# Cross-attention scores contracted per 32-row group of four heads, with a smaller expanded key buffer built by GpSimd alone

A Trainium2 kernel in raw Bass, reviewed for correctness before it was run.

## The reference

~~~python
import numpy as np
import jax
import jax.numpy as jnp
def _softmax(x, axis=-1):
    return jax.nn.softmax(x, axis=axis)
def _gelu(x):
    return jax.nn.gelu(x, approximate=True)
def _silu(x):
    return jax.nn.silu(x)
def _sigmoid(x):
    return jax.nn.sigmoid(x)
def _layernorm(x, axis=-1, eps=1e-05):
    m = jnp.mean(x, axis=axis, keepdims=True)
    v = jnp.var(x, axis=axis, keepdims=True)
    return (x - m) / jnp.sqrt(v + eps)
def _scatter_add(tgt, idx, src, axis=0):
    return tgt.at[idx].add(src)
def _segment_sum(src, seg, n):
    return jax.ops.segment_sum(src, seg, n)
kernel_name = 'mk_decoder_postln_d1_seqx_r8_2612d7'
def setup_inputs(seed: int=0):
    np.random.seed(seed)
    _w = jnp.asarray
    def _rec_inputs():
        import jax
        import jax.numpy as jnp
        _rk = jax.random.key(seed)
        x = -0.0002928 + 1 * jax.random.normal(jax.random.fold_in(_rk, 1), (128, 64, 128), jnp.float32)
        _lenS = 64 - jax.random.randint(jax.random.fold_in(_rk, 7), (128,), 0, max(1, 64 // 4) + 1, jnp.int32)
        _lenS2 = 64 - jax.random.randint(jax.random.fold_in(_rk, 8), (128,), 0, max(1, 64 // 4) + 1, jnp.int32)
        _ctx_1024P = jax.random.normal(jax.random.fold_in(_rk, 11), (128, 16, 128), jnp.float32)
        _ctx_1024c = jax.random.dirichlet(jax.random.fold_in(_rk, 511), 0.3 * jnp.ones((16,), jnp.float32), (128, 64))
        _ctx_1024t = jnp.einsum('bsk,bkd->bsd', _ctx_1024c, _ctx_1024P)
        _ctx_1024t = _ctx_1024t * jax.lax.rsqrt(jnp.mean(jnp.square(_ctx_1024t)) + 1e-12) * 0.953939
        ctx_1024 = -1.39393e-06 + 0.999914 * (_ctx_1024t + 0.3 * jax.random.normal(jax.random.fold_in(_rk, 611), (128, 64, 128), jnp.float32))
        _validS = jnp.arange(64)[None, :] < _lenS[:, None]
        _validS2 = jnp.arange(64)[None, :] < _lenS2[:, None]
        _causal = jnp.tril(jnp.ones((64, 64), dtype=bool))
        mask_BxS2_ik0 = jnp.where(jnp.broadcast_to(_validS2[:, :], (128, 64)), 0, 1).astype(jnp.int32)
        return (x, ctx_1024, mask_BxS2_ik0)
    x, ctx_1024, mask_BxS2_ik0 = _rec_inputs()
    def _L0_attn_setup():
        import jax, jax.numpy as jnp
        import numpy as np
        D_MODEL, N_HEADS, D_FF = (128, 16, 512)
        SCALE = 0.1
        NUM_BITS = 8
        LEVELS = 1 << NUM_BITS
        HALF = LEVELS // 2
        MAX_EXP = 4
        EPS = 1e-05
        def pow2_weight(key, shape, max_exp=MAX_EXP):
            k1, k2 = jax.random.split(key)
            sign = jax.random.randint(k1, shape, -1, 2).astype(jnp.float32)
            e = jax.random.randint(k2, shape, max_exp, max_exp + 4).astype(jnp.float32)
            return sign * jnp.exp2(-e)
        def _layernorm(x, g, b):
            mu = jnp.mean(x, axis=-1, keepdims=True)
            var = jnp.var(x, axis=-1, keepdims=True)
            return (x - mu) * jax.lax.rsqrt(var + EPS) * g + b
        def _lookup_act(x):
            grid = (jnp.arange(LEVELS, dtype=jnp.float32) - HALF) * SCALE
            table = jax.nn.gelu(grid)
            idx = jnp.clip(jnp.round(x / SCALE).astype(jnp.int32) + HALF, 0, LEVELS - 1)
            return table[idx]
        def _linear_attention(x, wq, wk, wv, wo):
            B, S, D = x.shape
            H, Dh = (N_HEADS, D // N_HEADS)
            q = (x @ wq).reshape(B, S, H, Dh)
            k = (x @ wk).reshape(B, S, H, Dh)
            v = (x @ wv).reshape(B, S, H, Dh)
            phi_q = jax.nn.elu(q) + 1.0
            phi_k = jax.nn.elu(k) + 1.0
            kv = jnp.einsum('bshd,bshe->bhde', phi_k, v)
            z = jnp.sum(phi_k, axis=1)
            num = jnp.einsum('bshd,bhde->bshe', phi_q, kv)
            den = jnp.einsum('bshd,bhd->bsh', phi_q, z)[..., None] + 1e-06
            out = (num / den).reshape(B, S, D)
            return out @ wo
        key = jax.random.key(seed)
        ks = jax.random.split(key, 8)
        x = jax.random.normal(ks[0], (4, 256, D_MODEL), dtype=jnp.float32)
        return {'x': x, 'ln1_g': jnp.ones((D_MODEL,), jnp.float32), 'ln1_b': jnp.zeros((D_MODEL,), jnp.float32), 'wq': pow2_weight(ks[1], (D_MODEL, D_MODEL)), 'wk': pow2_weight(ks[2], (D_MODEL, D_MODEL)), 'wv': pow2_weight(ks[3], (D_MODEL, D_MODEL)), 'wo': pow2_weight(ks[4], (D_MODEL, D_MODEL)), 'ln2_g': jnp.ones((D_MODEL,), jnp.float32), 'ln2_b': jnp.zeros((D_MODEL,), jnp.float32), 'w1': pow2_weight(ks[5], (D_MODEL, D_FF)), 'w2': pow2_weight(ks[6], (D_FF, D_MODEL))}
    _L0_attn_all = _L0_attn_setup()
    _L0_attn_in = {k: v for k, v in _L0_attn_all.items() if k in ('ln1_g', 'ln1_b', 'wq', 'wk', 'wv', 'wo', 'ln2_g', 'ln2_b', 'w1', 'w2')}
    del _L0_attn_all
    def _L0_xattn_setup():
        import jax, jax.numpy as jnp
        import numpy as np
        B, S, D, H = (2, 256, 128, 16)
        DK = D // H
        SQRT_DK = DK ** 0.5
        NEG = -1000000000.0
        key = jax.random.key(seed)
        ks = jax.random.split(key, 7)
        scale = 1.0 / np.sqrt(D)
        return {'x': jax.random.normal(ks[0], (B, S, D), jnp.float32), 'encoder_output': jax.random.normal(ks[1], (B, S, D), jnp.float32), 'mask': jax.random.randint(ks[2], (B, S), 0, 2, jnp.int32), 'WQ': jax.random.normal(ks[3], (D, D), jnp.float32) * scale, 'WK': jax.random.normal(ks[4], (D, D), jnp.float32) * scale, 'WV': jax.random.normal(ks[5], (D, D), jnp.float32) * scale, 'WO': jax.random.normal(ks[6], (D, D), jnp.float32) * scale}
    _L0_xattn_all = _L0_xattn_setup()
    _L0_xattn_in = {k: v for k, v in _L0_xattn_all.items() if k in ('WQ', 'WK', 'WV', 'WO')}
    del _L0_xattn_all
    def _L0_ffn_setup():
        import jax, jax.numpy as jnp
        import numpy as np
        E = 8
        K = 2
        D = 128
        B, N = (4, 512)
        DC = 64
        key = jax.random.key(seed)
        ks = jax.random.split(key, 6)
        x = jax.random.normal(ks[0], (B, N, D), jnp.float32)
        cond = jax.random.normal(ks[1], (B, N, DC), jnp.float32)
        mask = jnp.ones((B, N), jnp.float32)
        W_shared = jax.random.normal(ks[2], (D, D), jnp.float32) * 0.02
        W_expert = jax.random.normal(ks[3], (D, D), jnp.float32) * 0.02
        W_gate = jax.random.normal(ks[4], (D, E - 1), jnp.float32) * 0.02
        bias = jnp.zeros((D,), jnp.float32)
        return dict(x=x, cond=cond, mask=mask, W_shared=W_shared, W_expert=W_expert, W_gate=W_gate, bias=bias)
    _L0_ffn_all = _L0_ffn_setup()
    _L0_ffn_in = {k: v for k, v in _L0_ffn_all.items() if k in ('cond', 'mask', 'W_shared', 'W_expert', 'W_gate', 'bias')}
    del _L0_ffn_all
    return {'x': x, 'ctx_1024': ctx_1024, 'mask_BxS2_ik0': mask_BxS2_ik0, 'L0_attn_ln1_g': _L0_attn_in['ln1_g'], 'L0_attn_ln1_b': _L0_attn_in['ln1_b'], 'L0_attn_wq': _L0_attn_in['wq'], 'L0_attn_wk': _L0_attn_in['wk'], 'L0_attn_wv': _L0_attn_in['wv'], 'L0_attn_wo': _L0_attn_in['wo'], 'L0_attn_ln2_g': _L0_attn_in['ln2_g'], 'L0_attn_ln2_b': _L0_attn_in['ln2_b'], 'L0_attn_w1': _L0_attn_in['w1'], 'L0_attn_w2': _L0_attn_in['w2'], 'L0_xattn_WQ': _L0_xattn_in['WQ'], 'L0_xattn_WK': _L0_xattn_in['WK'], 'L0_xattn_WV': _L0_xattn_in['WV'], 'L0_xattn_WO': _L0_xattn_in['WO'], 'L0_ffn_cond': _L0_ffn_in['cond'], 'L0_ffn_mask': _L0_ffn_in['mask'], 'L0_ffn_W_shared': _L0_ffn_in['W_shared'], 'L0_ffn_W_expert': _L0_ffn_in['W_expert'], 'L0_ffn_W_gate': _L0_ffn_in['W_gate'], 'L0_ffn_bias': _L0_ffn_in['bias']}
def reference(x, ctx_1024, mask_BxS2_ik0, L0_attn_ln1_g, L0_attn_ln1_b, L0_attn_wq, L0_attn_wk, L0_attn_wv, L0_attn_wo, L0_attn_ln2_g, L0_attn_ln2_b, L0_attn_w1, L0_attn_w2, L0_xattn_WQ, L0_xattn_WK, L0_xattn_WV, L0_xattn_WO, L0_ffn_cond, L0_ffn_mask, L0_ffn_W_shared, L0_ffn_W_expert, L0_ffn_W_gate, L0_ffn_bias):
    import jax
    import jax.numpy as jnp
    def _L0_attn_ref(x, ln1_g, ln1_b, wq, wk, wv, wo, ln2_g, ln2_b, w1, w2):
        import jax, jax.numpy as jnp
        import numpy as np
        D_MODEL, N_HEADS, D_FF = (128, 16, 512)
        SCALE = 0.1
        NUM_BITS = 8
        LEVELS = 1 << NUM_BITS
        HALF = LEVELS // 2
        MAX_EXP = 4
        EPS = 1e-05
        def pow2_weight(key, shape, max_exp=MAX_EXP):
            k1, k2 = jax.random.split(key)
            sign = jax.random.randint(k1, shape, -1, 2).astype(jnp.float32)
            e = jax.random.randint(k2, shape, max_exp, max_exp + 4).astype(jnp.float32)
            return sign * jnp.exp2(-e)
        def _layernorm(x, g, b):
            mu = jnp.mean(x, axis=-1, keepdims=True)
            var = jnp.var(x, axis=-1, keepdims=True)
            return (x - mu) * jax.lax.rsqrt(var + EPS) * g + b
        def _lookup_act(x):
            grid = (jnp.arange(LEVELS, dtype=jnp.float32) - HALF) * SCALE
            table = jax.nn.gelu(grid)
            idx = jnp.clip(jnp.round(x / SCALE).astype(jnp.int32) + HALF, 0, LEVELS - 1)
            return table[idx]
        def _linear_attention(x, wq, wk, wv, wo):
            B, S, D = x.shape
            H, Dh = (N_HEADS, D // N_HEADS)
            q = (x @ wq).reshape(B, S, H, Dh)
            k = (x @ wk).reshape(B, S, H, Dh)
            v = (x @ wv).reshape(B, S, H, Dh)
            phi_q = jax.nn.elu(q) + 1.0
            phi_k = jax.nn.elu(k) + 1.0
            kv = jnp.einsum('bshd,bshe->bhde', phi_k, v)
            z = jnp.sum(phi_k, axis=1)
            num = jnp.einsum('bshd,bhde->bshe', phi_q, kv)
            den = jnp.einsum('bshd,bhd->bsh', phi_q, z)[..., None] + 1e-06
            out = (num / den).reshape(B, S, D)
            return out @ wo
        x = x + _linear_attention(_layernorm(x, ln1_g, ln1_b), wq, wk, wv, wo)
        h = _layernorm(x, ln2_g, ln2_b)
        x = x + _lookup_act(h @ w1) @ w2
        return x
    def _L0_xattn_ref(x, encoder_output, mask, WQ, WK, WV, WO):
        import jax, jax.numpy as jnp
        import numpy as np
        B, S, D, H = (2, 256, 128, 16)
        DK = D // H
        SQRT_DK = DK ** 0.5
        NEG = -1000000000.0
        b, s, d = x.shape
        q = (x @ WQ).reshape(b, s, H, DK).transpose(0, 2, 1, 3)
        k = (encoder_output @ WK).reshape(b, s, H, DK).transpose(0, 2, 1, 3)
        v = (encoder_output @ WV).reshape(b, s, H, DK).transpose(0, 2, 1, 3)
        scores = jnp.einsum('bhqd,bhkd->bhqk', q, k) / SQRT_DK
        future = jnp.triu(jnp.ones((s, s), jnp.int32), 1)
        m = mask[:, None, :, None] + future[None, None, :, :]
        scores = jnp.where(m != 0, NEG, scores)
        attn = jax.nn.softmax(scores, axis=-1)
        ctx = jnp.einsum('bhqk,bhkd->bqhd', attn, v).reshape(b, s, d)
        return ctx @ WO
    def _L0_ffn_ref(x, cond, mask, W_shared, W_expert, W_gate, bias):
        import jax, jax.numpy as jnp
        import numpy as np
        E = 8
        K = 2
        D = 128
        B, N = (4, 512)
        DC = 64
        b, n, d = x.shape
        T = b * n
        xf = x.reshape(T, d)
        scores = jax.nn.softmax(xf @ W_gate, axis=-1)
        expert_weights, _ = jax.lax.top_k(scores, K)
        expert_weights = expert_weights / expert_weights.sum(-1, keepdims=True)
        expert_indices = (jnp.arange(T * K) % E).reshape(T, K)
        te = expert_indices.reshape(-1)
        w = expert_weights.reshape(-1)
        capacity = K * T // E
        order = jnp.argsort(te, stable=True)
        sorted_e = te[order]
        hist = jnp.bincount(te, length=E)
        starts = jnp.concatenate([jnp.zeros((1,), hist.dtype), jnp.cumsum(hist)[:-1]])
        pos = jnp.arange(T * K) - starts[sorted_e]
        valid = pos < capacity
        dest = jnp.where(valid, sorted_e * capacity + pos, E * capacity)
        tok = order // K
        gathered = jnp.zeros((E * capacity + 1, d), x.dtype).at[dest].set(xf[tok])
        gathered = gathered[:-1]
        y = gathered @ W_expert.T
        contrib = w[order][:, None] * y[jnp.minimum(dest, E * capacity - 1)]
        moe_out = jnp.zeros((T, d), x.dtype).at[tok].add(jnp.where(valid[:, None], contrib, 0.0))
        shared = xf @ W_shared.T
        out = (shared + moe_out + bias).reshape(b, n, d)
        return out
    x = _layernorm(x + _L0_attn_ref(x, L0_attn_ln1_g, L0_attn_ln1_b, L0_attn_wq, L0_attn_wk, L0_attn_wv, L0_attn_wo, L0_attn_ln2_g, L0_attn_ln2_b, L0_attn_w1, L0_attn_w2), axis=-1)
    x = _layernorm(x + _L0_xattn_ref(x, ctx_1024, mask_BxS2_ik0, L0_xattn_WQ, L0_xattn_WK, L0_xattn_WV, L0_xattn_WO), axis=-1)
    x = _layernorm(x + _L0_ffn_ref(x, L0_ffn_cond, L0_ffn_mask, L0_ffn_W_shared, L0_ffn_W_expert, L0_ffn_W_gate, L0_ffn_bias), axis=-1)
    return x
_drawn_inputs = setup_inputs
def setup_inputs(seed=0):
    import zlib
    import numpy as np
    out = dict(_drawn_inputs(seed))
    spreads = {'L0_attn_ln1_g': (1.0, 0.6),
     'L0_attn_ln1_b': (0.0, 0.8),
     'L0_attn_ln2_g': (1.0, 0.6),
     'L0_attn_ln2_b': (0.0, 2.0),
     'L0_ffn_bias': (0.0, 0.1)}
    factors = {'L0_attn_wq': 8.0,
     'L0_attn_wk': 8.0,
     'L0_attn_wv': 6.595,
     'L0_attn_wo': 6.545,
     'L0_ffn_W_gate': 64.0}
    for name, (base, spread) in spreads.items():
        noise = np.random.default_rng([zlib.crc32(name.encode()), seed]).standard_normal(out[name].shape)
        drawn = base * np.exp(spread * noise) if base else spread * noise
        out[name] = jnp.asarray(drawn.astype(out[name].dtype))
    for name, factor in factors.items():
        out[name] = (out[name] * factor).astype(out[name].dtype)
    return out
~~~

## The kernel before

This version passed the check below.

Parts that the change does not touch are left out, as marked.

~~~python
from contextlib import ExitStack
import numpy as np
import concourse.bass as bass
from concourse import mybir
F32 = mybir.dt.float32
BF16 = mybir.dt.bfloat16
I32 = mybir.dt.int32
I8 = mybir.dt.int8
ALU = mybir.AluOpType
ACT = mybir.ActivationFunctionType
AX = mybir.AxisListType
P = 128
B, S, D = 128, 64, 128
H = 16
DH = D // H
FF = 512
NF = FF // P
NT = B * S // P
TG = 4
NG = NT // TG
GW = TG * P
HV = DH + 1
HH = H // 2
FH = D // 2
QB = 4
QW = P // QB
HDMA = 5
ARENA = 2 * HH * GW
KDMA = 2 * HDMA * 16
NE = 7
TOPW = 8
MOE_BANK = [5, 4, 6, 5]
EPS = 1e-5
DEN_EPS = 1e-6
QSTEP = 0.1
NEG = -2.0 ** 32
LOWEST = -3.0e38
def decoder_layer(nc, x, ctx, mask, ln1_g, ln1_b, wq, wk, wv, wo, ln2_g, ln2_b, w1, w2,
                  xq, xk, xv, xo, w_shared_t, w_expert_t, w_gate, bias, out):
    es = ExitStack()
    def sb(name, shape, dt=F32):
        return es.enter_context(nc.sbuf_tensor(name, shape, dt))
    def pb(name, shape, dt=F32):
        return es.enter_context(nc.psum_tensor(name, shape, dt))
    def sem(name):
        return es.enter_context(nc.semaphore(name))
    x_tiles = x.rearrange("(n p) d -> p n d", p=P)
    out_tiles = out.rearrange("(n p) d -> p n d", p=P)
    with es:
        X = sb("X", [P, NT, D])
# ... lines 51 to 57 left out
        w_xk = sb("w_xk", [P, D])
        w_xv = sb("w_xv", [P, D])
        w_xo = sb("w_xo", [P, D])
        w_moe = sb("w_moe", [P, 2 * D + NE])
        affine = sb("affine", [P, 4])
        bias_bc = sb("bias_bc", [P, D])
        mask_i = sb("mask_i", [P, NT], I32)
        row_scale = sb("row_scale", [P, NT])
        row_masked = sb("row_masked", [P, NT])
        ident = sb("ident", [P, P])
        ident_bf = sb("ident_bf", [P, P], BF16)
        head_mask = sb("head_mask", [P, HH, HV])
        half_mask = sb("half_mask", [P, HH])
        causal = sb("causal", [P, HH, S])
        causal_bf = sb("causal_bf", [P, HH * S], BF16)
        minus_half = sb("minus_half", [P, TG])
        minus_one = sb("minus_one", [P, TG])
        stats = sb("stats", [P, TG, 6])
        mv = [sb(f"mv{i}", [P, TG, 2]) for i in range(2)]
        veps = sb("veps", [P, TG])
        rstd = [sb(f"rstd{i}", [P, TG]) for i in range(2)]
        negm = sb("negm", [P, TG])
        offs = [sb(f"offs{i}", [P, TG]) for i in range(2)]
        stats_b = sb("stats_b", [P, TG, 6])
        mv_b = sb("mv_b", [P, TG, 2])
# ... lines 83 to 91 left out
        xn = [sb(f"xn{i}", [P, TG, D]) for i in range(2)]
        hT = [sb(f"hT{i}", [P, GW]) for i in range(2)]
        att = [sb(f"att{i}", [P, TG, D]) for i in range(2)]
        attT = sb("attT", [P, GW])
        proj_sb = [sb(f"proj_sb{i}", [P, TG, D]) for i in range(2)]
        den = sb("den", [P, 2, TG * HH])
        rec = sb("rec", [P, 2, TG * HH])
        lev = [sb(f"lev{f}", [P, GW], I8) for f in range(NF)]
        gel = sb("gel", [P, 2, NF, GW])
        big = gel[:, :, :, :].rearrange("p q f n -> p (q f n)")
        s_late = big[:, 0:1024]
        s_early = [big[:, 1024:2048], sb("s_early1", [P, H * S])[:, :]]
        pT = [big[:, 2048 + 1024 * i:2048 + 1024 * (i + 1)] for i in range(2)]
        cT = [sb(f"cT{i}", [P, GW]) for i in range(2)]
        yT = sb("yT", [P, GW])
        qT = [sb(f"qT{i}", [P, GW]) for i in range(2)]
        k_sb = sb("k_sb", [P, GW])
        v2 = [sb(f"v2{i}", [P, 2 * TG, HH, 2, HV]) for i in range(2)]
        neg_max = [sb(f"neg_max{i}", [P, H]) for i in range(2)]
        y2 = sb("y2", [P, TG, D])
        y2T = sb("y2T", [P, GW])
        moe_out = [sb(f"moe_out{i}", [P, TG, 2 * D + TOPW]) for i in range(2)]
        top = sb("top", [P, TG, TOPW])
        top_e = sb("top_e", [P, TG, TOPW])
        top_z = sb("top_z", [P, TG])
        top_p = sb("top_p", [P, TG, 2])
        top_s = sb("top_s", [P, TG])
        top_w = sb("top_w", [P, TG, 2])
        top_sum = sb("top_sum", [P, TG])
        with ExitStack() as early_memory:
            arena = early_memory.enter_context(nc.sbuf_tensor("arena", [P, ARENA], F32))
        k_exp = [sb(f"k_exp{i}", [P, HH, GW]) for i in range(2)]
        used = 0
        def part(*shape):
            nonlocal used
            size = int(np.prod(shape))
            used += size
            flat = arena[:, used - size:used]
            names = "abc"[:len(shape)]
            if len(shape) == 1:
                return flat
            return flat.rearrange(f"p ({' '.join(names)}) -> p {' '.join(names)}",
                                  **{n: d for n, d in zip(names, shape)})
        expqk = [part(2, GW) for _ in range(2)]
        phi_q = [part(GW) for _ in range(2)]
        phi_k = [part(TG, D) for _ in range(2)]
        v_ext = [part(TG, H * HV) for _ in range(2)]
        kv_m = [part(2, TG, HH * HV) for _ in range(2)]
        pair = [pb(f"pair{i}", [P, 2, 512]) for i in range(4)]
        def bank(i):
            return pair[i // 2][:, i % 2, :]
        w1_loaded, w_loaded = sem("w1_loaded"), sem("w_loaded")
        x_loaded = [sem(f"x_loaded{i}") for i in range(2)]
# ... lines 145 to 147 left out
        passed = {e.engine: sem(f"passed_{n}") for n, e in
                  (("act", nc.scalar), ("dve", nc.vector), ("pool", nc.gpsimd), ("sp", nc.sync))}
        class Norm:
            def __init__(self, name):
# ... lines 152 to 159 left out
        kvsum_done, kvm_ready, num_done = sem("kvsum_done"), sem("kvm_ready"), sem("num_done")
        den_ready, rec_ready, att_ready = sem("den_ready"), sem("rec_ready"), sem("att_ready")
        att_xposed, attT_ready, proj_done = sem("att_xposed"), sem("attT_ready"), sem("proj_done")
        projsb_ready = sem("projsb_ready")
        x1_ready, xs_ready = sem("x1_ready"), sem("xs_ready")
        h2_xposed, h2T_ready = sem("h2_xposed"), sem("h2T_ready")
        up_done, gel_ready = sem("up_done"), sem("gel_ready")
        lev_even, lev_odd = sem("lev_even"), sem("lev_odd")
        down_done, ysum_ready = sem("down_done"), sem("ysum_ready")
        y_xposed, yT_ready = sem("y_xposed"), sem("yT_ready")
        xq_done, xk_done, q_ready, k_ready = (sem(n) for n in
            ("xq_done", "xk_done", "q_ready", "k_ready"))
        zeroed = sem("zeroed")
        kexp_ready = sem("kexp_ready")
        kexp_loaded = [sem(f"kexp_loaded{i}") for i in range(2)]
        xv_done, v2_ready = sem("xv_done"), sem("v2_ready")
        s_done, max_ready, sub_ready, exp_ready = (sem(n) for n in
            ("s_done", "max_ready", "sub_ready", "exp_ready"))
        p_xposed, pT_ready, pv_done = sem("p_xposed"), sem("pT_ready"), sem("pv_done")
        future_ready = sem("future_ready")
        xrec_ready, xatt_ready, xatt_xposed, xattT_ready = (sem(n) for n in
            ("xrec_ready", "xatt_ready", "xatt_xposed", "xattT_ready"))
        xproj_done, y1_ready, y2_xposed, y2T_ready, bias_ready = (sem(n) for n in
            ("xproj_done", "y1_ready", "y2_xposed", "y2T_ready", "bias_ready"))
        moe_done, moe_ready = sem("moe_done"), sem("moe_ready")
        top_ready, topd_ready, tope_ready, gate_step, osum_ready = (sem(n) for n in
            ("top_ready", "topd_ready", "tope_ready", "gate_step", "osum_ready"))
        block = es.enter_context(nc.Block())
        def after(eng, semaphore, count):
            if not isinstance(count, int) or count > 0:
                eng.wait_ge(semaphore, count)
        def apart(eng):
            eng.sem_inc(passed[eng.engine])
        def early(s):
            return isinstance(s, int) and s < 0
        def second_norm(g):
            return NG <= g < NG + 2
        def pipeline(eng, step, first=-1, last=NG):
            for s in range(first, last + 1):
                step(s, s % 2)
        def exists(g):
            return not isinstance(g, int) or 0 <= g < NG
        def up_bank(s, f):
            return (6, 7, 2, 3)[f] if s == 0 else 2 + f
        def first_bank(g, usual):
            return 1 if g == 0 else usual
        def shifted(n, half):
            return 3 * (n // 2) + (3 if n % 2 else half + 1)
        def probability_rows(n):
            return s_early[n // 2 % 2] if n % 2 else s_late
        def tiles(g):
            return bass.ds(g * TG, TG)
        def ln_statistics(dve, ln, g, rows, stats, mv, used, count):
            after(dve, ln.mv, g)
            apart(dve)
            for t in range(TG):
                last = nc.vector.bn_stats(stats[:, t, :], rows(t))
            last.then_inc(ln.stats, 1)
            dve.wait_ge(ln.stats, g + 1)
            apart(dve)
            after(dve, used, count)
            apart(dve)
            for t in range(TG):
                last = nc.vector.bn_aggr(mv[:, t, :], stats[:, t, :])
            last.then_inc(ln.mv, 1)
        def ln_deviation(pool, ln, g, mv, veps, rstd):
            after(pool, ln.rstd, g)
            pool.wait_ge(ln.mv, g + 1)
            apart(pool)
            nc.gpsimd.tensor_scalar(veps[:, :], mv[:, :, 1], EPS, None, ALU.add).then_inc(ln.eps, 1)
            pool.wait_ge(ln.eps, g + 1)
            nc.gpsimd.tensor_tensor(rstd[:, :], veps[:, :], minus_half[:, :], ALU.pow)\
                .then_inc(ln.rstd, 1)
        def ln_offset(pool, ln, g, mv, negm, rstd, offs):
# ... lines 234 to 237 left out
            nc.gpsimd.tensor_tensor(offs[:, :], negm[:, :], rstd[:, :], ALU.mult)\
                .then_inc(ln.offs, 1)
        def ln_rows_pool(pool, ln, g, rows, outs, mv, negm, rstd):
            after(pool, ln.done, g)
            nc.gpsimd.tensor_tensor(negm[:, :], mv[:, :, 0], minus_one[:, :], ALU.mult)\
# ... lines 243 to 245 left out
            for t in range(TG):
                last = nc.gpsimd.tensor_scalar(outs(t), rows(t), negm[:, t:t + 1], rstd[:, t:t + 1],
                                               ALU.add, ALU.mult)
            last.then_inc(ln.done, 1)
        def ln_rows_act(act, ln, g, rows, outs, rstd, offs):
            act.wait_ge(ln.offs, g * 2 + 2)
            apart(act)
            for t in range(TG):
                last = nc.scalar.activation(outs(t), rows(t), ACT.Identity, bias=offs[:, t:t + 1],
                                            scale=rstd[:, t:t + 1])
            last.then_inc(ln.done, 1)
        def ln_rows(dve, ln, g, rows, outs, mv, rstd):
            dve.wait_ge(ln.rstd, g + 1)
            for t in range(TG):
                last = nc.vector.tensor_scalar(outs(t), rows(t), mv[:, t, 0:1], rstd[:, t:t + 1],
                                               ALU.subtract, ALU.mult)
            last.then_inc(ln.done, 1)
        weights1_sp = [(w_kv[:, 0:D], wk), (w_kv[:, D:2 * D], wv), (w_o[:, :], wo)]
# ... lines 264 to 271 left out
        ALL_WEIGHTS = 16 * len(weights)
        @block.sync
        def _(sp):
            def load_x(g, p):
                sp.dma_start(X[:, tiles(g), :], x_tiles[:, tiles(g), :]).then_inc(x_loaded[p], 16)
            def load_ctx(g, p):
                sp.dma_start(cT[p][:, :], ctx[:, GW * g:GW * (g + 1)])\
                    .then_inc(ctx_loaded[p], 16)
            def store(g):
                sp.wait_ge(ln_c.done, g + 1)
                sp.dma_start(out_tiles[:, tiles(g), :], X[:, tiles(g), :]).then_inc(out_stored, 16)
            load_x(0, 0)
            for dst, src in weights1_sp:
                sp.dma_start(dst, src).then_inc(w1_loaded, 16)
            load_x(1, 1)
            for dst, src in weights:
                sp.dma_start(dst, src).then_inc(w_loaded, 16)
            for g in range(2, NG):
                sp.wait_ge(x_loaded[g % 2], g // 2 * 16)
                load_x(g, g % 2)
            load_ctx(0, 0)
            def spread_k(g, q):
                sp.wait_ge(k_ready, g + 1)
                apart(sp)
                after(sp, s_done, g * TG - TG)
                if isinstance(g, int) and g < 2:
                    sp.wait_ge(zeroed, g + 1)
                for b in range(2):
                    for h in range(HDMA):
                        rows = slice(b * S + h * DH, b * S + (h + 1) * DH)
                        sp.dma_start(k_exp[q][rows, h, :], k_sb[rows, :])\
                            .then_inc(kexp_loaded[q], 16)
            def phase3(s, p):
                if exists(s + 1):
                    spread_k(s + 1, 1 - p)
                if exists(s + 2):
                    after(sp, xv_done, s + 1)
                    load_ctx(s + 2, p)
                if exists(s - 2):
                    store(s - 2)
            pipeline(sp, phase3, last=NG + 1)
            sp.wait_ge(out_stored, 16 * NG)
        @block.gpsimd
        def _(pool):
            count = 0
            def const(op):
                nonlocal count
                count += 1
# ... lines 320 to 326 left out
            def rows2(g, p):
# ... lines 328 to 331 left out
                ln_rows_pool(pool, ln2, g, lambda t: X1[:, g * TG + t, :],
                             lambda t: xn[p][:, t, :], mv[p], negm, rstd[p])
            select = nc.gpsimd.affine_select
            nc.gpsimd.memset(minus_half[:, :], -0.5)
            nc.gpsimd.memset(minus_one[:, :], -1.0)
            const(nc.gpsimd.memset(ident[:, :], 0.0))
            const(select(out=ident[:, :], in_=ident[:, :], compare_op=ALU.not_equal, fill=1.0,
                         base=0, pattern=[[-1, P]], channel_multiplier=1))
            const(nc.gpsimd.memset(head_mask[:, :, :], 1.0))
            for b in range(2):
                m = head_mask[b * FH:(b + 1) * FH, :, :]
                const(select(out=m, in_=m, compare_op=ALU.is_ge, fill=0.0, base=0,
                             pattern=[[-DH, HH], [0, HV]], channel_multiplier=1))
                const(select(out=m, in_=m, compare_op=ALU.is_ge, fill=0.0, base=DH - 1,
                             pattern=[[DH, HH], [0, HV]], channel_multiplier=-1))
            for i in range(2):
                heads = v_ext[i].rearrange("p t (h e) -> p t h e", e=HV)
                const(nc.gpsimd.memset(heads[:, :, :, DH:HV], 1.0))
                pool.sem_inc(const_ready)
                rows1(i, i)
            const(nc.gpsimd.memset(causal[:, :, :], 0.0))
            const(nc.gpsimd.memset(half_mask[:, :], 1.0))
            for b in range(2):
                m = half_mask[b * S:(b + 1) * S, :]
                const(select(out=m, in_=m, compare_op=ALU.is_ge, fill=0.0, base=0,
                             pattern=[[-DH, HH]], channel_multiplier=1))
                const(select(out=m, in_=m, compare_op=ALU.is_ge, fill=0.0, base=DH - 1,
                             pattern=[[DH, HH]], channel_multiplier=-1))
                c = causal[b * S:(b + 1) * S, :, :]
                const(select(out=c, in_=c, compare_op=ALU.is_ge, fill=NEG, base=S - QW,
                             pattern=[[0, HH], [-1, S]], channel_multiplier=1))
            for i in range(2):
                const(nc.gpsimd.memset(v2[i][:, :, :, :, :], 0.0))
                for h in range(2):
                    const(nc.gpsimd.memset(v2[i][h * S:(h + 1) * S, :, :, h, DH:HV], 1.0))
                const(nc.gpsimd.memset(moe_out[i][:, :, 2 * D + NE:], LOWEST))
            pool.sem_inc(const_ready)
            def phase1(s, p):
                if exists(s - 2):
                    r = s - 2
                    pool.wait_ge(projsb_ready, r + 1)
                    apart(pool)
                    nc.gpsimd.tensor_tensor(X1[:, tiles(r), :], X[:, tiles(r), :],
                                            proj_sb[p][:, :, :], ALU.add).then_inc(x1_ready, 1)
                if exists(s + 3):
                    rows1(s + 3, 1 - p)
                if second_norm(s + 3):
                    rows2(s + 3 - NG, 1 - p)
            def phase2(s, p):
                if exists(s):
                    nc.gpsimd.tensor_tensor(X[:, tiles(s), :], X[:, tiles(s), :],
                                            X1[:, tiles(s), :], ALU.add).then_inc(xs_ready, 1)
                if exists(s + 2):
                    ln_deviation(pool, ln2, s + 2, mv[p], veps, rstd[p])
                if exists(s - 1):
                    after(pool, ln_a.done, s - 2)
                    ln_deviation(pool, ln_a, s - 1, mv_b, veps_b, rstd_b[1 - p])
                    ln_offset(pool, ln_a, s - 1, mv_b, negm_b, rstd_b[1 - p], offs_b[1 - p])
            def spread_k(g, q):
                pool.wait_ge(k_ready, g + 1)
                after(pool, s_done, g * TG - TG)
                for h in range(HDMA, HH):
                    last = nc.gpsimd.tensor_scalar(k_exp[q][:, h, :], k_sb[:, :],
                                                   half_mask[:, h:h + 1], 0.0, ALU.mult, ALU.add)
                last.then_inc(kexp_ready, 1)
            def zero(buffer):
                nc.gpsimd.memset(buffer[:, 0:HDMA, :], 0.0).then_inc(zeroed, 1)
            def future_keys(m):
                if m < 2:
                    pool.wait_ge(const_dve, 5)
                    pool.wait_ge(down_done, NG)
                else:
                    pool.wait_ge(p_xposed, 2 * m - 2)
                rows = s_early[m % 2].rearrange("p (h k) -> p h k", k=S)[:, :, QW:]
                nc.gpsimd.tensor_copy(rows, row_masked[:, 2 * m + 1:2 * m + 2].unsqueeze(2)
                                      .broadcast_to([P, H, S - QW])).then_inc(future_ready, 1)
            def phase3(s, p):
                if exists(s):
                    future_keys(2 * s + 1)
                g, q = s + 1, 1 - p
                if exists(g):
                    spread_k(g, q)
                if exists(s - 2):
                    pool.wait_ge(moe_ready, (s - 1) * TG)
                    nc.gpsimd.tensor_tensor(moe_out[p][:, :, 0:D], moe_out[p][:, :, 0:D],
                                            bias_bc[:, :].unsqueeze(1).broadcast_to([P, TG, D]),
                                            ALU.add).then_inc(bias_ready, 1)
                if exists(s - 1):
                    r = s - 1
# ... lines 421 to 424 left out
                if exists(s - 2):
                    o = s - 2
                    ln_deviation(pool, ln_c, o, mv_c, veps_c, rstd_c)
                    ln_rows_pool(pool, ln_c, o, lambda t: moe_out[p][:, t, 0:D],
                                 lambda t: X[:, o * TG + t, :], mv_c, negm_c, rstd_c)
                if exists(s + 1) and not early(s):
                    future_keys(2 * s + 2)
            pipeline(pool, phase1, last=NG)
            phase2(0, 0)
            phase1(NG + 1, 1)
            phase2(1, 1)
            pool.wait_ge(x1_ready, NG)
            for s in range(2):
                zero(k_exp[s])
            pipeline(pool, phase2, first=2, last=NG - 4)
            pool.wait_ge(w_loaded, ALL_WEIGHTS)
            spread_k(0, 0)
            phase2(NG - 3, 1)
            phase2(NG - 2, 0)
            phase2(NG - 1, 1)
            phase2(NG, 0)
            future_keys(0)
            phase3(0, 0)
            pool.wait_ge(ln_a.done, NG)
            pipeline(pool, phase3, first=1, last=NG + 1)
        @block.scalar
        def _(act):
# ... lines 452 to 541 left out
            def copy_y(g):
                act.wait_ge(y_xposed, g + 1)
                after(act, xq_done, g)
                nc.scalar.activation(yT[:, :], bank(first_bank(g, 4)), ACT.Copy)\
                    .then_inc(yT_ready, 1)
            def copy_q(g, q):
                act.wait_ge(xq_done, g + 1)
                after(act, s_done, g * TG - TG)
                nc.scalar.activation(qT[q][:, :], bank(first_bank(g, 4)), ACT.Copy)\
                    .then_inc(q_ready, 1)
            def copy_k(g, q):
                act.wait_ge(xk_done, g + 1)
                if g > 0:
                    act.wait_ge(kexp_ready, g)
                    act.wait_ge(kexp_loaded[1 - q], (g - 1 - (1 - q)) * (KDMA // 2) + KDMA)
                nc.scalar.activation(k_sb[:, :], bank(first_bank(g, 5)), ACT.Copy)\
                    .then_inc(k_ready, 1)
            def copy_v(g, q):
                after(act, pv_done, g * TG - TG)
                act.wait_ge(xv_done, g + 1)
                for h in range(2):
                    rows = slice(h * S, (h + 1) * S)
                    last = nc.scalar.activation(
                        v2[q][rows, :, :, h, 0:DH],
                        bank(first_bank(g, 4))[rows, :].rearrange("p (b i e) -> p b i e", i=HH, e=DH),
                        ACT.Copy)
                last.then_inc(v2_ready, 1)
            def probabilities(n):
                for half in range(1 if n % 2 else 2):
                    act.wait_ge(sub_ready, shifted(n, half))
                    rows = probability_rows(n).rearrange("p (h k) -> p h k", k=S)
                    part = rows[:, :, 0:QW] if n % 2 else rows[:, HH * half:HH * (half + 1), :]
                    nc.scalar.activation(part, part, ACT.Exp, scale=row_scale[:, n:n + 1])\
                        .then_inc(exp_ready, 1)
            def copy_pT(n, par):
                act.wait_ge(p_xposed, n + 1)
                after(act, pv_done, n - 1)
                nc.scalar.activation(pT[par], pair[par][:, :, :].rearrange("p a c -> p (a c)"),
                                     ACT.Copy).then_inc(pT_ready, 1)
            def collect(n, t, p):
# ... lines 582 to 638 left out
        def _(dve):
# ... lines 640 to 646 left out
            def constants():
                dve.wait_ge(w_loaded, ALL_WEIGHTS)
                nc.vector.tensor_scalar(row_scale[:, :], mask_i[:, :], 0.0, float(DH) ** -0.5,
                                        ALU.is_equal, ALU.mult).then_inc(const_dve, 1)
                nc.vector.tensor_scalar(row_masked[:, :], mask_i[:, :], 0.0, None,
                                        ALU.not_equal).then_inc(const_dve, 1)
                dve.wait_ge(const_ready, 3)
                nc.vector.tensor_copy(ident_bf[:, :], ident[:, :]).then_inc(const_dve, 1)
                nc.vector.tensor_tensor(w_moe[:, 0:D], w_moe[:, 0:D], ident[:, :], ALU.add)\
                    .then_inc(const_dve, 1)
# ... lines 657 to 666 left out
            def kv_sum(s, p):
                dve.wait_ge(kvsum_done, s + 1)
                after(dve, num_done, s - 1)
                nc.vector.tensor_tensor(
                    kv_m[p],
                    pair[1][:, :, 0:TG * HH * HV].rearrange("p b (t c) -> p b t c", t=TG),
                    head_mask[:, :, :].rearrange("p h e -> p (h e)").unsqueeze(1).unsqueeze(1)
                    .broadcast_to([P, 2, TG, HH * HV]), ALU.mult).then_inc(kvm_ready, 1)
            def attend(s, p):
                dve.wait_ge(num_done, s + 1)
# ... lines 677 to 695 left out
            def phase1(s, p):
# ... lines 697 to 705 left out
                if exists(g):
                    dve.wait_ge(expq_ready, g + 1)
                    after(dve, num_done, g - 1)
                    nc.vector.scalar_tensor_tensor(phi_q[q][:, :], bank(1), 1.0, expqk[q][:, 0, :],
                                                   ALU.add, ALU.max).then_inc(phiq_ready, 1)
                if exists(s):
                    attend(s, p)
# ... lines 713 to 745 left out
            def xattend(n, p, t):
                dve.wait_ge(pv_done, n + 1)
                src = bank(7)[:, 0:H * HV].rearrange("p (h e) -> p h e", e=HV)
                nc.vector.reciprocal(rec[:, 0, 0:H], src[:, :, DH]).then_inc(xrec_ready, 1)
                dve.wait_ge(xrec_ready, n + 1)
                nc.vector.tensor_tensor(att[p][:, t, :].rearrange("p (h e) -> p h e", e=DH),
                                        src[:, :, 0:DH],
                                        rec[:, 0, 0:H].unsqueeze(2).broadcast_to([P, H, DH]),
                                        ALU.mult).then_inc(xatt_ready, 1)
            def shift(n, par):
                dve.wait_ge(s_done, n + 1)
                width = QW if n % 2 else S
                scores = pair[par][:, :, 0:HH * width].rearrange("p a (h k) -> p a h k", k=width)
                nc.vector.tensor_reduce(neg_max[par][:, :].rearrange("p (a h) -> p a h", a=2), scores,
                                        AX.X, ALU.max, negate=True).then_inc(max_ready, 1)
                dve.wait_ge(max_ready, n + 1)
                after(dve, p_xposed, n - 3 if n % 2 else n - 1)
                rows = probability_rows(n).rearrange("p (h k) -> p h k", k=S)
                if n % 2:
                    nc.vector.tensor_tensor(
                        rows.rearrange("p (a h) k -> p a h k", a=2)[:, :, :, 0:QW], scores,
                        neg_max[par][:, :].rearrange("p (a h) -> p a h", a=2).unsqueeze(3)
                        .broadcast_to([P, 2, HH, QW]), ALU.add).then_inc(sub_ready, 1)
                else:
                    for half in range(2):
                        heads = slice(HH * half, HH * (half + 1))
                        nc.vector.tensor_tensor(
                            rows[:, heads, :], scores[:, half, :, :],
                            neg_max[par][:, heads].unsqueeze(2).broadcast_to([P, HH, S]),
                            ALU.add).then_inc(sub_ready, 1)
            def gate_top(g, p):
                apart(dve)
# ... lines 778 to 849 left out
        def _(pe):
# ... lines 851 to 946 left out
            def up(s, p, f):
# ... lines 948 to 951 left out
                else:
                    after(pe, lev_odd if f % 2 else lev_even, s * 2 - 2 + f // 2 + 1)
                nc.tensor.matmul(bank(up_bank(s, f)), w_1[:, P * f:P * (f + 1)], hT[p][:, :],
                                 start=True, stop=True).then_inc(up_done, 1)
            def phase2(s, p, blocks=range(NF)):
                g, q, r = s + 1, 1 - p, s - 1
# ... lines 958 to 964 left out
                if s == NG - 4:
                    pe.wait_ge(k_ready, 1)
                    project_v(0, 0)
                if s == NG - 3:
# ... lines 969 to 978 left out
                for t in range(TG):
                    if t == 2 and exists(g):
                        xpose_rows2(g, q)
                    if exists(r):
                        if t == 0:
                            pe.wait_ge(gel_ready, r * NF + NF)
                            after(pe, ysum_ready, r - 1)
                        for f in range(NF):
                            last = nc.tensor.matmul(bank(6 + q)[:, P * t:P * (t + 1)],
                                                    gel[:, q, f, P * t:P * (t + 1)], w_2[:, f, :],
                                                    start=(f == 0), stop=(f == NF - 1))
                if exists(r):
                    last.then_inc(down_done, 1)
            def scores(n, t, p):
                after(pe, pT_ready, n - 1)
                first, width = (0, QW) if n % 2 else (QW, S)
                for half in range(2):
                    rows = slice(half * FH, (half + 1) * FH)
                    for b in range(QB):
                        batch = (t // 2 * QB + b) * S
                        keys = k_exp[p][rows, :, batch:batch + width]
                        nc.tensor.matmul(pair[t % 2][b * QW:(b + 1) * QW, half, 0:HH * width],
                                         qT[p][rows, batch + first:batch + first + QW], keys,
                                         start=True, stop=False)
                for half in range(2):
                    rows = slice(half * FH, half * FH + QW)
                    future = causal_bf[rows, :].rearrange("p (h k) -> p h k", k=S)[:, :, S - width:]
                    for b in range(QB):
                        last = nc.tensor.matmul(pair[t % 2][b * QW:(b + 1) * QW, half, 0:HH * width],
                                                ident_bf[rows, rows], future,
                                                start=False, stop=True)
                last.then_inc(s_done, 1)
            def turn_probabilities(n, t):
                flat = pair[t % 2][:, :, :].rearrange("p a c -> p (a c)")
                for i in range(HH):
                    if i % (HH // 2) == 0:
                        pe.wait_ge(exp_ready, shifted(n, 2 * i // HH))
                    if i == 0 and n % 2:
                        pe.wait_ge(future_ready, n // 2 + 1)
                    last = nc.tensor.transpose(flat[:, P * i:P * (i + 1)],
                                               probability_rows(n)[:, P * i:P * (i + 1)], ident[:, :])
                last.then_inc(p_xposed, 1)
            def weigh_values(n, t, p):
                pe.wait_ge(pT_ready, n + 1)
                after(pe, xatt_ready, n)
                for i in range(HH):
                    for b in range(QB):
                        last = nc.tensor.matmul(
                            bank(7)[b * QW:(b + 1) * QW, 2 * HV * i:2 * HV * (i + 1)],
                            pT[t % 2][:, P * i + b * QW:P * i + (b + 1) * QW],
                            v2[p][:, t // 2 * QB + b, i, :, :].rearrange("p h e -> p (h e)"),
                            start=True, stop=True)
                last.then_inc(pv_done, 1)
            def project_qk(src, w, dst, done):
                nc.tensor.matmul(dst, w[:, :], src[:, :], start=True, stop=True).then_inc(done, 1)
            def turn_y(g):
                pe.wait_ge(ln_a.done, g + 1)
                transposes(X[:, tiles(g), :], bank(first_bank(g, 4)), y_xposed)
            def first_scores(g, q):
                pe.wait_ge(kexp_ready, g + 1)
                pe.wait_ge(kexp_loaded[q], (g - q) * (KDMA // 2) + KDMA)
                pe.wait_ge(q_ready, g + 1)
                scores(g * TG, 0, q)
            def project_v(g, q):
                for u in range(2 * TG):
                    for h in range(2):
                        last = nc.tensor.matmul(bank(first_bank(g, 4))[h * S:(h + 1) * S,
                                                                       FH * u:FH * (u + 1)],
                                                cT[q][:, S * u:S * (u + 1)],
                                                w_xv[:, FH * h:FH * (h + 1)],
                                                start=True, stop=True)
                last.then_inc(xv_done, 1)
            def moe(g, t):
                nc.tensor.matmul(bank(MOE_BANK[t])[:, 0:2 * D + NE], y2T[:, P * t:P * (t + 1)],
                                 w_moe[:, :], start=True, stop=True).then_inc(moe_done, 1)
            def phase3(s, p, slots=range(TG)):
                g, q, r = s + 1, 1 - p, s - 1
                for t in slots:
# ... lines 1057 to 1072 left out
                    if t == 1 and exists(r):
                        pe.wait_ge(xattT_ready, r + 1)
                        for u in range(TG):
                            last = nc.tensor.matmul(bank(6)[:, P * u:P * (u + 1)],
                                                    attT[:, P * u:P * (u + 1)], w_xo[:, :],
                                                    start=True, stop=True)
                        last.then_inc(xproj_done, 1)
                    if t == 2 and exists(g):
                        pe.wait_ge(q_ready, g + 1)
                        project_v(g, q)
                    if t == 0 and exists(g):
                        pe.wait_ge(ctx_loaded[q], (g - q) * 8 + 16)
                        after(pe, moe_ready, s * TG - TG)
                        after(pe, k_ready, g)
                        project_qk(cT[q], w_xk, bank(5), xk_done)
                    if t == 0 and exists(r):
# ... lines 1089 to 1104 left out
                    if t == 3 and exists(r):
                        pe.wait_ge(y2T_ready, r + 1)
                        if exists(g):
                            pe.wait_ge(v2_ready, g + 1)
                            pe.wait_ge(k_ready, g + 1)
                        for u in range(TG - 1):
                            moe(r, u)
# ... lines 1112 to 1120 left out
_ORDER = ["x", "ctx_1024", "mask_BxS2_ik0", "L0_attn_ln1_g", "L0_attn_ln1_b", "L0_attn_wq",
# ... lines 1122 to 1124 left out
def kernel(**inputs):
# ... lines 1126 to 1141 left out
    for n in _ORDER:
        v = np.ascontiguousarray(a[n])
        arrays[f"in_{n}"] = v
        args.append(nc.dram_tensor(f"in_{n}", v.shape, mybir.dt.from_np(v.dtype),
                                   kind="ExternalInput").ap())
    args.append(nc.dram_tensor("out_rows", (tokens, width), F32, kind="ExternalOutput").ap())
# ... lines 1148 to 1151 left out
~~~

## The change

The change halves the expanded key buffer: each group of 32 rows holds four heads, so `k_exp` needs four masked copies of K instead of eight. GpSimd writes all of them by multiplying with `quad_mask`, so the spreading DMAs, the initial zeroing and their semaphores disappear. The scores become four K=32 matmuls per batch block, one for each row group, each filling the columns of its four heads. The causal term is written first with `start=True`, and the score matmuls accumulate onto it.

~~~diff
--- before.py
+++ after.py
@@ -23,11 +23,10 @@
 HH = H // 2
 FH = D // 2
 QB = 4
 QW = P // QB
-HDMA = 5
+HQ = H // 4
 ARENA = 2 * HH * GW
-KDMA = 2 * HDMA * 16
 NE = 7
 TOPW = 8
 MOE_BANK = [5, 4, 6, 5]
 EPS = 1e-5
@@ -66,9 +65,9 @@
         row_masked = sb("row_masked", [P, NT])
         ident = sb("ident", [P, P])
         ident_bf = sb("ident_bf", [P, P], BF16)
         head_mask = sb("head_mask", [P, HH, HV])
-        half_mask = sb("half_mask", [P, HH])
+        quad_mask = sb("quad_mask", [P, HQ])
         causal = sb("causal", [P, HH, S])
         causal_bf = sb("causal_bf", [P, HH * S], BF16)
         minus_half = sb("minus_half", [P, TG])
         minus_one = sb("minus_one", [P, TG])
@@ -119,9 +118,9 @@
         top_w = sb("top_w", [P, TG, 2])
         top_sum = sb("top_sum", [P, TG])
         with ExitStack() as early_memory:
             arena = early_memory.enter_context(nc.sbuf_tensor("arena", [P, ARENA], F32))
-        k_exp = [sb(f"k_exp{i}", [P, HH, GW]) for i in range(2)]
+        k_exp = [sb(f"k_exp{i}", [P, HQ, GW]) for i in range(2)]
         used = 0
         def part(*shape):
             nonlocal used
             size = int(np.prod(shape))
@@ -168,11 +167,9 @@
         down_done, ysum_ready = sem("down_done"), sem("ysum_ready")
         y_xposed, yT_ready = sem("y_xposed"), sem("yT_ready")
         xq_done, xk_done, q_ready, k_ready = (sem(n) for n in
             ("xq_done", "xk_done", "q_ready", "k_ready"))
-        zeroed = sem("zeroed")
         kexp_ready = sem("kexp_ready")
-        kexp_loaded = [sem(f"kexp_loaded{i}") for i in range(2)]
         xv_done, v2_ready = sem("xv_done"), sem("v2_ready")
         s_done, max_ready, sub_ready, exp_ready = (sem(n) for n in
             ("s_done", "max_ready", "sub_ready", "exp_ready"))
         p_xposed, pT_ready, pv_done = sem("p_xposed"), sem("pT_ready"), sem("pv_done")
@@ -289,22 +286,9 @@
             for g in range(2, NG):
                 sp.wait_ge(x_loaded[g % 2], g // 2 * 16)
                 load_x(g, g % 2)
             load_ctx(0, 0)
-            def spread_k(g, q):
-                sp.wait_ge(k_ready, g + 1)
-                apart(sp)
-                after(sp, s_done, g * TG - TG)
-                if isinstance(g, int) and g < 2:
-                    sp.wait_ge(zeroed, g + 1)
-                for b in range(2):
-                    for h in range(HDMA):
-                        rows = slice(b * S + h * DH, b * S + (h + 1) * DH)
-                        sp.dma_start(k_exp[q][rows, h, :], k_sb[rows, :])\
-                            .then_inc(kexp_loaded[q], 16)
             def phase3(s, p):
-                if exists(s + 1):
-                    spread_k(s + 1, 1 - p)
                 if exists(s + 2):
                     after(sp, xv_done, s + 1)
                     load_ctx(s + 2, p)
                 if exists(s - 2):
@@ -349,15 +333,16 @@
                 const(nc.gpsimd.memset(heads[:, :, :, DH:HV], 1.0))
                 pool.sem_inc(const_ready)
                 rows1(i, i)
             const(nc.gpsimd.memset(causal[:, :, :], 0.0))
-            const(nc.gpsimd.memset(half_mask[:, :], 1.0))
+            const(nc.gpsimd.memset(quad_mask[:, :], 1.0))
+            for b in range(4):
+                m = quad_mask[b * QW:(b + 1) * QW, :]
+                const(select(out=m, in_=m, compare_op=ALU.is_ge, fill=0.0, base=0,
+                             pattern=[[-DH, HQ]], channel_multiplier=1))
+                const(select(out=m, in_=m, compare_op=ALU.is_ge, fill=0.0, base=DH - 1,
+                             pattern=[[DH, HQ]], channel_multiplier=-1))
             for b in range(2):
-                m = half_mask[b * S:(b + 1) * S, :]
-                const(select(out=m, in_=m, compare_op=ALU.is_ge, fill=0.0, base=0,
-                             pattern=[[-DH, HH]], channel_multiplier=1))
-                const(select(out=m, in_=m, compare_op=ALU.is_ge, fill=0.0, base=DH - 1,
-                             pattern=[[DH, HH]], channel_multiplier=-1))
                 c = causal[b * S:(b + 1) * S, :, :]
                 const(select(out=c, in_=c, compare_op=ALU.is_ge, fill=NEG, base=S - QW,
                              pattern=[[0, HH], [-1, S]], channel_multiplier=1))
             for i in range(2):
@@ -389,14 +374,12 @@
                     ln_offset(pool, ln_a, s - 1, mv_b, negm_b, rstd_b[1 - p], offs_b[1 - p])
             def spread_k(g, q):
                 pool.wait_ge(k_ready, g + 1)
                 after(pool, s_done, g * TG - TG)
-                for h in range(HDMA, HH):
+                for h in range(HQ):
                     last = nc.gpsimd.tensor_scalar(k_exp[q][:, h, :], k_sb[:, :],
-                                                   half_mask[:, h:h + 1], 0.0, ALU.mult, ALU.add)
+                                                   quad_mask[:, h:h + 1], 0.0, ALU.mult, ALU.add)
                 last.then_inc(kexp_ready, 1)
-            def zero(buffer):
-                nc.gpsimd.memset(buffer[:, 0:HDMA, :], 0.0).then_inc(zeroed, 1)
             def future_keys(m):
                 if m < 2:
                     pool.wait_ge(const_dve, 5)
                     pool.wait_ge(down_done, NG)
@@ -433,10 +416,8 @@
             phase2(0, 0)
             phase1(NG + 1, 1)
             phase2(1, 1)
             pool.wait_ge(x1_ready, NG)
-            for s in range(2):
-                zero(k_exp[s])
             pipeline(pool, phase2, first=2, last=NG - 4)
             pool.wait_ge(w_loaded, ALL_WEIGHTS)
             spread_k(0, 0)
             phase2(NG - 3, 1)
@@ -550,11 +531,9 @@
                 nc.scalar.activation(qT[q][:, :], bank(first_bank(g, 4)), ACT.Copy)\
                     .then_inc(q_ready, 1)
             def copy_k(g, q):
                 act.wait_ge(xk_done, g + 1)
-                if g > 0:
-                    act.wait_ge(kexp_ready, g)
-                    act.wait_ge(kexp_loaded[1 - q], (g - 1 - (1 - q)) * (KDMA // 2) + KDMA)
+                after(act, kexp_ready, g)
                 nc.scalar.activation(k_sb[:, :], bank(first_bank(g, 5)), ACT.Copy)\
                     .then_inc(k_ready, 1)
             def copy_v(g, q):
                 after(act, pv_done, g * TG - TG)
@@ -992,22 +971,23 @@
             def scores(n, t, p):
                 after(pe, pT_ready, n - 1)
                 first, width = (0, QW) if n % 2 else (QW, S)
                 for half in range(2):
-                    rows = slice(half * FH, (half + 1) * FH)
-                    for b in range(QB):
-                        batch = (t // 2 * QB + b) * S
-                        keys = k_exp[p][rows, :, batch:batch + width]
-                        nc.tensor.matmul(pair[t % 2][b * QW:(b + 1) * QW, half, 0:HH * width],
-                                         qT[p][rows, batch + first:batch + first + QW], keys,
-                                         start=True, stop=False)
-                for half in range(2):
                     rows = slice(half * FH, half * FH + QW)
                     future = causal_bf[rows, :].rearrange("p (h k) -> p h k", k=S)[:, :, S - width:]
                     for b in range(QB):
-                        last = nc.tensor.matmul(pair[t % 2][b * QW:(b + 1) * QW, half, 0:HH * width],
-                                                ident_bf[rows, rows], future,
-                                                start=False, stop=True)
+                        nc.tensor.matmul(pair[t % 2][b * QW:(b + 1) * QW, half, 0:HH * width],
+                                         ident_bf[rows, rows], future, start=True, stop=False)
+                for quad in (0, 2, 1, 3):
+                    rows = slice(quad * QW, (quad + 1) * QW)
+                    heads = slice(quad % 2 * HQ * width, (quad % 2 + 1) * HQ * width)
+                    for b in range(QB):
+                        batch = (t // 2 * QB + b) * S
+                        last = nc.tensor.matmul(
+                            pair[t % 2][b * QW:(b + 1) * QW, quad // 2, heads],
+                            qT[p][rows, batch + first:batch + first + QW],
+                            k_exp[p][rows, :, batch:batch + width],
+                            start=False, stop=quad % 2 == 1)
                 last.then_inc(s_done, 1)
             def turn_probabilities(n, t):
                 flat = pair[t % 2][:, :, :].rearrange("p a c -> p (a c)")
                 for i in range(HH):
@@ -1035,9 +1015,8 @@
                 pe.wait_ge(ln_a.done, g + 1)
                 transposes(X[:, tiles(g), :], bank(first_bank(g, 4)), y_xposed)
             def first_scores(g, q):
                 pe.wait_ge(kexp_ready, g + 1)
-                pe.wait_ge(kexp_loaded[q], (g - q) * (KDMA // 2) + KDMA)
                 pe.wait_ge(q_ready, g + 1)
                 scores(g * TG, 0, q)
             def project_v(g, q):
                 for u in range(2 * TG):
~~~

## The check

The check is the build for the chip, then a run in the instruction-level simulator with its race detector on. The run must end, and the outputs must be finite and agree with the reference within bounds. The ways it can end:

A. it passes
B. a data race: two accesses to the same memory (SBUF, PSUM or DRAM) that nothing orders, a PSUM bank conflict among them
C. a semaphore race: a wait that different increments can meet, or an increment or clear that is not ordered with a wait and can change what the wait sees
D. deadlock or hang: instructions wait on each other for ever, whether the build finds the cycle, the simulator stops, or the run times out
E. NaN or inf turns up in an output or on the way
F. wrong values: finite, but they differ from the reference by more than the check allows
G. a read of memory that was never written or still holds another tile's data, or an access out of bounds
H. the build refuses the kernel: no space, an operand or instruction that the hardware rules do not allow, or a check of the builder such as low-precision accumulation
I. the chip stops the program with an error

## The review, before the run

**Key expansion.**
- `quad_mask` keeps p−8h ≥ 0 and 7−p+8h ≥ 0 within each 32-row block. That is head h's eight rows, for four heads.
- All four `tensor_scalar` instructions write all 128 partitions and 512 columns, so dropping `zero()` leaves nothing unwritten.
- The mask slices start at 0, 32, 64 and 96 with 32 partitions each, which is legal. `const` counts its own steps, so the extra selects do not upset a fixed count.

**Memory under `k_exp`.**
- The two buffers now take 2·4·512 = 4096 floats of the old arena, which holds 8192. The arena parts use 6400.
- No later `sb()` is visible that could land on the uncovered half.
- `k_exp[0]` lies over `expqk`, and `k_exp[1]` over `phi_q` and `phi_k`. `pool.wait_ge(x1_ready, NG)` still precedes `spread_k(0, 0)`, so phase 1 is finished.

**Semaphores.**
- `k_sb`: `after(act, kexp_ready, g)` waits for the spreads of groups 0..g−1. Pool is now the only reader, so the removed `kexp_loaded` wait is not missed.
- `k_exp[q]`: `after(pool, s_done, g * TG - TG)` covers the last score of group g−2.
- PE still waits `kexp_ready` g+1 and `q_ready` g+1.
- On SP, `load_ctx(1, 1)` now goes out early into an unused `cT[1]`. Later loads wait for `xv_done` s+1, the last reader of that buffer. No new wait cycle appears.

**Indices and numerics.**
- The head is 4·quad+h, the bank is quad//2, and the column is (quad%2·4+h)·width+k. This matches the `shift` layout.
- Even tiles give 256 columns per matmul and odd tiles 128.
- NEG is −2^32, exact in bf16. Adding the score after it rather than before still leaves a masked value near −2^32, and unmasked entries are 0 + score.

**Accumulation flags.**
- The causal matmul starts the group over the columns of all eight heads, setting their written bits. No later score matmul uses `start=True`, so nothing clears them.
- `stop=quad % 2 == 1` never names the first four heads' columns. The PSUM page of the Trainium skill says the last flag has no hardware effect. A checker that tracks groups by address could still object.

**PE row groups against PSUM banks: the least trusted place.**
- Before, each bank had one row region. Half 0 used rows 0–63 and then 0–31, into bank 0 of the pair. Half 1 used rows 64–127 and then 64–95, into bank 1. Matmuls sharing a bank overlapped in rows, while disjoint row groups went to different banks.
- Now quads 0 and 1 (rows 0–31 and 32–63) both write `pair[t % 2][b * QW:(b + 1) * QW, 0, heads]`. Quads 2 and 3 do the same in bank 1. Different columns do not help, because the collision unit is the bank and 32-partition quadrant.
- The Trainium skill's PSUM page says two TensorE writes from different row tiles into one bank and quadrant collide when simultaneous, and that software must keep them apart.
- The order `(0, 2, 1, 3)` only puts distance between them. For b=0, quad 1 comes eight matmuls after quad 0, with quad 0's other three blocks and quad 2's four between. These are all other array tiles.
- The Trainium skill's TensorE page has independent tiles starting about 4 ns apart, so about 32 ns. One warm stream of 256 columns needs at least 107 ns.
- Quad 1 also accumulates onto causal values written from row group 0, again with no wait. The only semaphore action is the final `last.then_inc(s_done, 1)`, apart from the wait at entry, so nothing orders quad 0 against quad 1 or quad 2 against quad 3.

In-order arithmetic would give right values, so a failure should be an unordered-access or bank-conflict report at the first `scores`. If the checker treats all PE writes as ordered, the version passes.

Chances: A 41%, B 45%, C 1%, D 1%, E 1%, F 3%, G 1%, H 5%, I 2%.

Forecast: B

## The result

The version failed with a data race.

~~~text
PsumBankConflict: PSUM bank conflict (core 0): PE WRITE(pair0) and the earlier PE WRITE(pair0) both use PSUM bank 0, partitions 0-31, and nothing orders them: the earlier instruction is PE instruction #1167 and engine PE is only synchronized with PE instructions through #1146. PSUM collision: two Tensor Engine matmuls from different row tiles (stationary operands at SBUF partitions 0 and 32, tiling mode 32x32) write the same PSUM bank quadrant (partitions 0-31 and 0-31) without ordering. The PE array runs different row tiles of one tiling mode concurrently; on trn2 this is NRT error 1004 (PSUM_COLLISION) at 4 or more fp32 columns per matmul and silently wrong sums at 1-2 columns. Order the two with a semaphore wait, or put them on different banks. (neuron-cc's scheduler fences such pairs, in a pass concourse does not run; Tile serializes the accesses to each PSUM bank.)
Prior Instruction I-7556 :  PE Matmult out=[dt.float32@pair0_set:[[1024, 32], [1, 256]]] in=[dt.float32@k_exp0_set:[[2048, 32], [512, 4], [1, 64]], dt.float32@qT0_set+32:[[512, 32], [1, 32]]] start_tensor_calc=False stop_tensor_calc=False tile_size=(32, 32) tile_position=(0, 0) 
Current Instruction I-7564 :  PE Matmult out=[dt.float32@pair0_set+256:[[1024, 32], [1, 256]]] in=[dt.float32@k_exp0_set+65536:[[2048, 32], [512, 4], [1, 64]], dt.float32@qT0_set+16416:[[512, 32], [1, 32]]] start_tensor_calc=False stop_tensor_calc=True tile_size=(32, 32) tile_position=(32, 0) 
~~~

## Why

**What collides.** In the new `scores`, the loop `for quad in (0, 2, 1, 3)` takes both operands from `rows = slice(quad * QW, (quad + 1) * QW)`. Each quad is therefore its own 32-row tile of the PE array. The output is `pair[t % 2][b * QW:(b + 1) * QW, quad // 2, heads]`, so quads 0 and 1 share one bank of the pair and quads 2 and 3 share the other. `heads` separates them only by column. For a given `b` they also share the same 32 partitions.

**Decoding the message.**
- The prior instruction writes `pair0` at offset 0, 256 columns, reading `k_exp0` from partition 0 and `qT0` at offset 32. Its tile position is (0, 0), which is quad 0, b = 0.
- The current one writes `pair0` at +256 and reads `k_exp0` at +65536. The row pitch is 2048, so that is partition 32. Its `qT0` offset is 16416 = 32·512 + 32. Its tile position is (32, 0), which is quad 1, b = 0.
- Offset 32 within the row means batch 0 and `first = QW`, an even tile. With `pair0` and batch 0 this is t = 0 of an even group.
- Quad 0's four blocks and quad 2's four blocks come before quad 1's first block, so quad 1 b = 0 is eight matmuls after quad 0 b = 0. The instruction names, I-7556 and I-7564, also differ by eight.

**Why nothing orders them.** The only wait inside `scores` is `after(pe, pT_ready, n - 1)`, at entry. The only increment is `last.then_inc(s_done, 1)`, at the end. PE program order does not count between different row tiles of one tiling mode, because the array runs those concurrently. The message says PE is synchronized with itself only through #1146, and the prior write is #1167.

The same flaw holds for the other values of `b`, for quads 2 and 3 in the second bank, and between the causal matmul of a half and its second quad. The causal matmul of half 0 uses rows 0–31, and that of half 1 uses rows 64–95. The run stopped at its first report, so these are read from the code.

**Why the old form passed.** Half 0 used rows 0–63 and then rows 0–31, both starting at partition 0, into one bank. Half 1 started at 64 for both steps and used the other bank. Within `scores`, no bank received two different row starts.

**What has nothing to do with it.** The way `k_exp` is filled (`quad_mask`, the GpSimd `spread_k`) and the removal of `zeroed` and `kexp_loaded` play no part in the report. The four-copy layout of `k_exp` matters only because it calls for the 32-row split in `scores`. Writing the causal term first is not the cause either. Quad 0 uses the causal matmul's own row tile, and no conflict between those two was reported.

**Smallest repair (not run).** No repair is shown. Add one semaphore, here called `quads_done`:
- increment it on the last matmul of quad 2 (b = 3);
- before quad 1, let PE wait for it to reach n + 1.

`scores` increments once per tile, as it does for `s_done`, so the count fits. Matmuls complete in program order by the Trainium skill's TensorE page. One wait therefore covers the causal matmuls, quad 0 and quad 2, and so orders quads 1 and 3 behind them. This is real ordering and does not merely quiet the checker. The other remedy the message names is separate banks, but four row tiles would need four banks per tile, and each pair has two.

**Not settled.** No run shows whether the rest of the version is right, including its values and the stop flag that only quads 1 and 3 set. The time the wait would cost is also unknown.

## On a chip

Yes, if the two matmuls overlap: the tool message and the Trainium skill's PSUM page give error 1004 on trn2 for different row tiles writing one bank quadrant at 4 or more fp32 columns, and here each writes 256. No chip run of this kernel is shown, so how often a pair eight matmuls apart would overlap is not known.

## The review in hindsight

The review named the cause and the right letter. The deciding step was to list row tile, bank and partition quadrant per matmul: "Now quads 0 and 1 (rows 0–31 and 32–63) both write `pair[t % 2][b * QW:(b + 1) * QW, 0, heads]`", together with "The only semaphore action is the final `last.then_inc(s_done, 1)`". It also saw that distinct columns do not help and that `(0, 2, 1, 3)` only adds distance. Its count of eight matmuls between quad 0 and quad 1 matches the reported pair.

A caveat, not an error: the overlap estimate sets a 4 ns start interval against a stream time of 107 ns for 256 columns. That stream time comes from bf16 measurements, while `k_exp` and `qT` are fp32; the review gives it as a lower bound ("at least 107 ns"). The verdict did not need the estimate, since the missing wait is enough. Chances of 45% for B against 41% for A left the forecast close, although the skill page had already stated the rule.

## What to carry to other kernels

When a contraction is split into smaller row groups, list for every matmul its row tile, PSUM bank and 32-partition quadrant. Two different row tiles of one tiling mode that write one bank and quadrant need a semaphore wait or an explicit drain between them, or separate banks. Disjoint columns, PE program order and other matmuls placed in between are not ordering. This includes accumulating onto a value that another row tile wrote.
